# A change to a kernel

A Trainium2 kernel in Tile for eight cores. Each change is traced through the code before it is run; then its result is given, and at the end why.

## The inputs

From the reference program:

~~~python
kernel_name = 'mk_xattn_ffn_d1_seqx_r4_787368'
~~~

The reference program's inputs, by name, type and shape, before any split over the cores:

~~~text
x: bfloat16 [8, 512, 256]
ctx_1024: bfloat16 [8, 1601, 256]
L0_xattn_Wq: bfloat16 [256, 256]
L0_xattn_bq: bfloat16 [256]
L0_xattn_Wk: bfloat16 [256, 256]
L0_xattn_bk: bfloat16 [256]
L0_xattn_Wv: bfloat16 [256, 256]
L0_xattn_bv: bfloat16 [256]
L0_xattn_Wo: bfloat16 [256, 256]
L0_xattn_bo: bfloat16 [256]
L0_ffn_wq: bfloat16 [256, 256]
L0_ffn_wk: bfloat16 [256, 256]
L0_ffn_wv: bfloat16 [256, 256]
L0_ffn_wo: bfloat16 [256, 256]
L0_ffn_w_router: bfloat16 [256, 8]
L0_ffn_wg: bfloat16 [8, 256, 704]
L0_ffn_wu: bfloat16 [8, 256, 704]
L0_ffn_wd: bfloat16 [8, 704, 256]
L0_ffn_g1: bfloat16 [256]
L0_ffn_g2: bfloat16 [256]
~~~

## The kernel

This version passes the check below.

~~~python
import numpy as np
import ml_dtypes
from concourse import mybir
from concourse.kernels.custom_comms.mesh import tile_mesh_allgather_device
AF = mybir.ActivationFunctionType
ALU = mybir.AluOpType
AX = mybir.AxisListType
F32, BF, HF = mybir.dt.float32, mybir.dt.bfloat16, mybir.dt.float16
U32 = mybir.dt.uint32
NT, T = 4, 128
KV, NKV = 1601, 13
REM = KV - 12 * 128
E = 18
NE, HID = 8, 704
LIMIT = 3600.0
NH = NE * HID // 128
def input_shard_spec():
    b = (("core_a", "core_b", "hbm"), None, None)
    return {"x": b, "ctx_1024": b}
def tables():
    t = {}
    t["identb"] = np.eye(128).astype(ml_dtypes.bfloat16)
    inv = 1.0 / 10000.0 ** (np.arange(0, 16, 2, dtype=np.float32) / 16)
    fr = np.einsum("i,j->ij", np.arange(512, dtype=np.float32), inv.astype(np.float32))
    cosT = np.zeros((128, 512), np.float16)
    sinT = np.zeros((128, 512), np.float16)
    aug = np.zeros((128, 1), np.float32)
    for j in range(4):
        for d in range(16):
            cosT[32 * j + d] = np.cos(fr[:, d % 8])
            sinT[32 * j + d] = np.sin(fr[:, d % 8])
        aug[32 * j + 16] = 1.0
    t["cosT"], t["sinT"], t["aug"] = cosT, sinT, aug
    i = np.arange(128)
    up = np.where(i[None, :] > i[:, None], -1e30, 0.0)
    t["maskqk"] = up.astype(ml_dtypes.bfloat16)
    t["maskkq"] = np.tile(up.T, (1, 4)).astype(ml_dtypes.bfloat16)
    sel = np.zeros((128, 4), np.float32)
    for j in range(4):
        sel[32 * j:32 * j + 16, j] = 1.0
    t["sel"] = sel.astype(ml_dtypes.bfloat16)
    t["iota8"] = np.tile(np.arange(8, dtype=np.float32), (128, 1))
    return t
def kernel(tc, ins, outs):
    nc = tc.nc
    PE, V, A, G = nc.tensor, nc.vector, nc.scalar, nc.gpsimd
    out = outs[0]
    tab = tables()
    from contextlib import ExitStack
    with ExitStack() as st:
        cst = st.enter_context(tc.sbuf_pool(name="cst", bufs=1))
        wk1 = st.enter_context(tc.sbuf_pool(name="wk1", bufs=2))
        pbuf = st.enter_context(tc.sbuf_pool(name="pbuf", bufs=8))
        psS = st.enter_context(tc.psum_pool(name="psS", bufs=3))
        psO = st.enter_context(tc.psum_pool(name="psO", bufs=1))
        psM = st.enter_context(tc.psum_pool(name="psM", bufs=2))
        psW = st.enter_context(tc.psum_pool(name="psW", bufs=2))
        start = tc.sbuf_pool(name="start", bufs=1)
        startp = start.__enter__()
        EARLY = ("c_sb", "c_rem", "ctT", "xn", "xnT", "w_L0_xattn", "L0_xattn_Wk_T", "L0_xattn_Wq_T", "L0_xattn_Wv_T", "brow", "sqk", "sqq", "x_sb", "bob", "w_L0_ffn_wq", "w_L0_ffn_wk", "bvb")
        def sbt(name, shape, dt):
            return (startp if name.startswith(EARLY) else cst).tile(shape, dt, name=name)
        def const(name, q):
            a = tab[name]
            dt = {np.dtype(np.float32): F32, np.dtype(np.float16): HF, np.dtype(ml_dtypes.bfloat16): BF}[a.dtype]
            d = nc.inline_tensor(a, name="tab_" + name)
            s = sbt(name, list(a.shape), dt)
            q.dma_start(out=s[:], in_=d[:])
            return s
        def S_tile(shape=(128, 512), dt=F32):
            return psS.tile(list(shape), dt, name="S", tag="S")
        def M_tile(shape=(128, 512), dt=F32):
            return psM.tile(list(shape), dt, name="M", tag="M")
        def W_tile(shape=(128, 512), dt=F32):
            return psW.tile(list(shape), dt, name="W", tag="W")
        flip = [0]
        def X_tile(shape=(128, 512), dt=F32):
            flip[0] ^= 1
            return (M_tile if flip[0] else W_tile)(shape, dt)
        wsrc = {}
        def load_w(n, q, cols=256):
            s = sbt("w_" + n, [128, 2, cols], BF)
            q.dma_start(out=s[:], in_=ins[n][:, :].rearrange("(c p) o -> p c o", p=128))
            wsrc[n] = s
            return s
        brow = sbt("brow", [1, 2, 16, 32], BF)
        V.memset(brow[:], 0.0)
        V.memset(brow[:, 1, :, 16:17], 1.0)
        one1 = sbt("one1", [1, 1], BF)
        V.memset(one1[:], 1.0)
        qbd = [sbt(f"qbd{i}", [128, 4, 4, 128], HF) for i in range(2)]
        qbd2 = [sbt(f"qbs{i}", [128, 4, 4, 128], HF) for i in range(2)]
        wTs = {}
        for n in ("L0_xattn_Wk", "L0_xattn_Wq"):
            wTs[n] = sbt(n + "_T", [128, 2, 16, 32], BF)
            V.memset(wTs[n][:, :, :, 16:32], 0.0)
        V.memset(qbd[0][:], 0.0)
        mhalf = sbt("mhalf", [128, 4], F32)
        G.memset(mhalf[:], -0.5)
        Va = sbt("Va", [128, NKV, 16, E], BF)
        G.memset(Va[:, :, :, 16:18], 1.0)
        xsrc = ins["x"][0, :, :].rearrange("(t p) d -> p t d", p=128)
        csrc = ins["ctx_1024"][0, 0:1536, :].rearrange("(p n) d -> p n d", p=128)
        x_sb = sbt("x_sb", [128, NT, 256], BF)
        c_sb = sbt("c_sb", [128, 12, 256], BF)
        c_rem = sbt("c_rem", [REM, 256], BF)
        identb = const("identb", nc.sync)
        nc.scalar.dma_start(out=x_sb[:, 0, :], in_=xsrc[:, 0, :])
        nc.sync.dma_start(out=c_sb[:, 0:4, :], in_=csrc[:, 0:4, :])
        load_w("L0_xattn_Wk", nc.scalar)
        load_w("L0_xattn_Wq", nc.scalar)
        for bi, n in enumerate(("L0_xattn_bq", "L0_xattn_bk")):
            nc.gpsimd.dma_start(out=brow[:, bi, :, 0:16], in_=ins[n][:].rearrange("(o h d) -> o h d", o=1, d=16))
        nc.sync.dma_start(out=c_sb[:, 4:8, :], in_=csrc[:, 4:8, :])
        load_w("L0_xattn_Wv", nc.scalar)
        bvb = sbt("bvb", [128, 2, 256], BF)
        for k in range(2):
            nc.scalar.dma_start(out=bvb[:, k, :], in_=ins["L0_xattn_bv"][:].partition_broadcast(128))
        nc.sync.dma_start(out=c_sb[:, 8:12, :], in_=csrc[:, 8:12, :])
        nc.sync.dma_start(out=c_rem[:], in_=ins["ctx_1024"][0, 1536:KV, :])
        nc.sync.dma_start(out=x_sb[:, 1:NT, :], in_=xsrc[:, 1:NT, :])
        bob = sbt("bob", [128, 256], BF)
        nc.sync.dma_start(out=bob[:], in_=ins["L0_xattn_bo"][:].partition_broadcast(128))
        aug, sel = const("aug", nc.sync), const("sel", nc.sync)
        load_w("L0_xattn_Wo", nc.sync)
        fw = {n: load_w("L0_ffn_" + n, nc.sync) for n in ("wq", "wk", "wv", "wo")}
        cosT, sinT = const("cosT", nc.sync), const("sinT", nc.sync)
        maskqk, maskkq = const("maskqk", nc.sync), const("maskkq", nc.sync)
        iota8 = const("iota8", nc.sync)
        gcol = sbt("gcol", [128, 2, 2], BF)
        for k, n in enumerate(("L0_ffn_g1", "L0_ffn_g2")):
            nc.sync.dma_start(out=gcol[:, k, :], in_=ins[n][:].rearrange("(c p) -> p c", p=128))
        wr = load_w("L0_ffn_w_router", nc.sync, cols=8)
        wg = sbt("wg", [128, 2, NE, HID], BF)
        wu = sbt("wu", [128, 2, NE, HID], BF)
        gsrc = ins["L0_ffn_wg"][:, :, :].rearrange("e (c p) h -> p c e h", p=128)
        usrc = ins["L0_ffn_wu"][:, :, :].rearrange("e (c p) h -> p c e h", p=128)
        dsrc = ins["L0_ffn_wd"][:, :, :].rearrange("e h d -> (e h) d").rearrange("(k p) d -> p k d", p=128)
        for e in range(0, NE, 2):
            for c in range(2):
                nc.sync.dma_start(out=wg[:, c, e:e + 2, :], in_=gsrc[:, c, e:e + 2, :])
                nc.sync.dma_start(out=wu[:, c, e:e + 2, :], in_=usrc[:, c, e:e + 2, :])
        wgf = wg[:].rearrange("p c e h -> p c (e h)")
        wuf = wu[:].rearrange("p c e h -> p c (e h)")
        identh = sbt("identh", [128, 128], HF)
        identf = sbt("identf", [128, 128], F32)
        V.tensor_copy(out=identh[:], in_=identb[:])
        def wT(n, eng):
            src = wsrc[n]
            pt = X_tile((128, 2, 2, 128), BF)
            for ci in range(2):
                for oc in range(2):
                    PE.transpose(out=pt[:, ci, oc, :], in_=src[:, oc, ci * 128:(ci + 1) * 128], identity=identb[:])
            if n in wTs:
                d = wTs[n]
                dst = d[:, :, :, 0:16]
                srcv = pt[:].rearrange("p c o (h d) -> p c (o h) d", d=16)
            else:
                d = sbt(n + "_T", [128, 2, 256], BF)
                dst = d[:]
                srcv = pt[:].rearrange("p c o k -> p c (o k)")
            if eng is V:
                V.tensor_copy(out=dst, in_=srcv)
            else:
                A.copy(out=dst, in_=srcv)
            return d
        kT = sbt("kT", [128, 4, KV], HF)
        ctT = sbt("ctT", [128, 2, KV], BF)
        sqk = [sbt(f"sqk{i}", [128, 4, 512], BF) for i in range(2)]
        sqq = sbt("sqq", [128, 4, 512], BF)
        qT = sbt("qT", [128, 4, 512], HF)
        mv = sbt("mv", [128, NT, 2], F32)
        rs = sbt("rs", [128, NT], F32)
        rs2 = sbt("rs2", [128, NT], F32)
        xn = sbt("xn", [128, NT, 256], HF)
        def ctx_T(gi):
            if gi < 3:
                pt = X_tile((128, 2, 4, 128), BF)
                for n in range(4):
                    for c in range(2):
                        PE.transpose(out=pt[:, c, n, :], in_=c_sb[:, gi * 4 + n, c * 128:(c + 1) * 128], identity=identb[:])
                for c in range(2):
                    dst, src = ctT[:, c, gi * 512:(gi + 1) * 512], pt[:, c].rearrange("p n k -> p (n k)")
                    if c == 0:
                        A.copy(out=dst, in_=src)
                    else:
                        V.tensor_copy(out=dst, in_=src)
            else:
                pt = X_tile((128, 2, 128), BF)
                for c in range(2):
                    PE.transpose(out=pt[:, c, 0:REM], in_=c_rem[:, c * 128:(c + 1) * 128], identity=identb[0:REM, 0:REM])
                A.copy(out=ctT[:, :, 1536:KV], in_=pt[:, :, 0:REM])
        def k_proj(gi, g):
            w = 512 if gi < 3 else REM
            pk = X_tile()
            for c in range(2):
                PE.matmul(pk[:, 0:w], lhsT=wTs["L0_xattn_Wk"][:, c, g * 4:g * 4 + 4, :].rearrange("p h d -> p (h d)"),
                          rhs=ctT[:, c, gi * 512:gi * 512 + w], start=c == 0, stop=c == 1)
            V.tensor_scalar(out=kT[:, g, gi * 512:gi * 512 + w], in0=pk[:, 0:w], scalar1=bkf[:, g:g + 1],
                            scalar2=None, op0=ALU.add)
            ks = kT[:, g, gi * 512:gi * 512 + w]
            G.tensor_tensor(out=sqk[gi % 2][:, g, 0:w], in0=ks, in1=ks, op=ALU.mult)
        def v_proj(n0, nn):
            w = 128 if n0 < 12 else REM
            pv = X_tile((128, 2, 256))
            for k in range(nn):
                n = n0 + k
                for c in range(2):
                    PE.matmul(pv[0:w, k, :], lhsT=ctT[:, c, n * 128:n * 128 + w], rhs=wvT[:, c, :],
                              start=c == 0, stop=c == 1)
            V.tensor_tensor(out=Va[0:w, n0:n0 + nn, :, 0:16],
                            in0=pv[0:w, 0:nn, :].rearrange("p n (h d) -> p n h d", d=16),
                            in1=bvb[0:w, 0:nn, :].rearrange("p n (h d) -> p n h d", d=16), op=ALU.add)
        def stats(src):
            s6 = wk1.tile([128, 6], F32, name="s6")
            V.bn_stats(out=s6[:], in_=src)
            return s6
        def x_norm(t0, t1):
            for t in range(t0, t1):
                s6 = stats(x_sb[:, t, :])
                V.bn_aggr(out=mv[:, t, :], in_=s6[:])
            V.tensor_scalar(out=rs[:, t0:t1], in0=mv[:, t0:t1, 1], scalar1=1e-5, scalar2=None, op0=ALU.add)
            G.tensor_tensor(out=rs2[:, t0:t1], in0=rs[:, t0:t1], in1=mhalf[:, 0:t1 - t0], op=ALU.pow)
            for t in range(t0, t1):
                V.tensor_scalar(out=xn[:, t, :], in0=x_sb[:, t, :], scalar1=mv[:, t, 0:1], scalar2=rs2[:, t:t + 1],
                                op0=ALU.subtract, op1=ALU.mult)
        def q_proj(t):
            pt = X_tile((128, 2, 128), HF)
            for c in range(2):
                PE.transpose(out=pt[:, c, :], in_=xn[:, t, c * 128:(c + 1) * 128], identity=identh[:])
            xnT = wk1.tile([128, 2, 128], HF, name="xnT")
            V.tensor_copy(out=xnT[:], in_=pt[:])
            pq = X_tile((128, 4, 128))
            for g in range(4):
                for c in range(2):
                    PE.matmul(pq[:, g, :], lhsT=wTs["L0_xattn_Wq"][:, c, g * 4:g * 4 + 4, :].rearrange("p h d -> p (h d)"),
                              rhs=xnT[:, c, :], start=c == 0, stop=c == 1)
            q1 = wk1.tile([128, 4, 128], F32, name="q1", bufs=1)
            V.tensor_tensor(out=q1[:], in0=pq[:], in1=bqf.unsqueeze(2).to_broadcast([128, 4, 128]), op=ALU.add)
            V.tensor_scalar(out=qT[:, :, t * 128:(t + 1) * 128], in0=q1[:], scalar1=0.25, scalar2=None, op0=ALU.mult)
        def q_blocks(t):
            for j in range(4):
                r = slice(32 * j, 32 * j + 32)
                V.tensor_copy(out=qbd[t % 2][r, :, j, :], in_=qT[r, :, t * 128:(t + 1) * 128])
        oaccs, mids = {}, {}
        UN = [(g, n) for n in range(NKV) for g in range(4)]
        def xattn(t, oacc=None):
            if t > 0:
                q_blocks(t)
            if oacc is None:
                oacc = psO.tile([128, 16, E], F32, name="oacc")
                oaccs[t] = oacc
            qb = qbd[t % 2]
            def pv(ui, P, w):
                g, n = UN[ui]
                for j in range(4):
                    PE.matmul(oacc[:, g * 4 + j, :], lhsT=P[0:w, j * 128:(j + 1) * 128], rhs=Va[0:w, n, g * 4 + j, :],
                              start=ui == 0 and j == 0, stop=ui == len(UN) - 1 and j == 3, skip_group_check=True)
            prev = []
            for ui, (g, n) in enumerate(UN):
                w = 128 if n < 12 else REM
                S = S_tile()
                PE.matmul(S[0:w, :], lhsT=kT[:, g, n * 128:n * 128 + w], rhs=qb[:, g, :, :].rearrange("p j q -> p (j q)"),
                          start=True, stop=True)
                P = pbuf.tile([128, 512], BF, name="P", tag="P")
                A.activation(out=P[0:w], in_=S[0:w], func=AF.Exp)
                prev.append((ui, P, w))
                if len(prev) > 2:
                    pv(*prev.pop(0))
                yield
            for p in prev:
                pv(*p)
            yield
        x_norm(0, 1)
        wkT = wT("L0_xattn_Wk", A)
        ctx_T(0)
        pb = X_tile((128, 2, 4))
        for bi in range(2):
            for g in range(4):
                PE.matmul(pb[:, bi, g:g + 1], lhsT=brow[:, bi, g * 4:g * 4 + 4, :].rearrange("o h d -> o (h d)"), rhs=one1[:],
                          start=True, stop=True)
        biasf = sbt("biasf", [128, 2, 4], F32)
        V.tensor_copy(out=biasf[:], in_=pb[:])
        bqf, bkf = biasf[:, 0, :], biasf[:, 1, :]
        wqT = wT("L0_xattn_Wq", V)
        k_proj(0, 0)
        q_proj(0)
        q_blocks(0)
        for g in range(1, 4):
            k_proj(0, g)
        wvT = wT("L0_xattn_Wv", V)
        rope = {n: (sbt(n + "_p", [128, 2, 16, 32], BF), sbt(n + "_r", [128, 2, 16, 32], BF)) for n in ("wq", "wk")}
        def rope_w(n, sc):
            d, r = rope[n]
            G.memset(d[:, :, :, 16:32], 0.0)
            G.memset(r[:, :, :, 16:32], 0.0)
            for c in range(2):
                sv = fw[n][:, c, :].rearrange("p (h d) -> p h d", d=16)
                G.tensor_scalar(out=d[:, c, :, 0:16], in0=sv, scalar1=sc, scalar2=1.0, op0=ALU.mult, op1=ALU.mult)
                G.tensor_scalar(out=r[:, c, :, 0:8], in0=sv[:, :, 8:16], scalar1=-sc, scalar2=1.0, op0=ALU.mult, op1=ALU.mult)
                G.tensor_scalar(out=r[:, c, :, 8:16], in0=sv[:, :, 0:8], scalar1=sc, scalar2=1.0, op0=ALU.mult, op1=ALU.mult)
        Vs = sbt("Vs", [128, NT, 16, E], HF)
        kf = sbt("kf", [128, 4, 512], HF)
        Mt = [sbt(f"Mt{i}", [128, 4, 4, 32], HF) for i in range(2)]
        xpb = sbt("xpb", [128, NT, 256], F32)
        gf = sbt("gf", [128, 2, 2], F32)
        wrf = sbt("wrf", [128, 2, 8], F32)
        nk, nk2 = sbt("nk", [128, 4], F32), sbt("nk2", [128, 2], F32)
        V.memset(nk[:], 0.0)
        def k_norm(gi):
            nn, w = (4, 128) if gi < 3 else (1, REM)
            pn = X_tile((128, 4, 4, 4))
            for g in range(4):
                for n in range(nn):
                    PE.matmul(pn[0:w, g, n, :], lhsT=sqk[gi % 2][:, g, n * 128:n * 128 + w], rhs=sel[:], start=True, stop=True)
            V.tensor_reduce(out=nk[0:w, gi:gi + 1], in_=pn[0:w, :, 0:nn, :], axis=AX.XYZ, op=ALU.max)
        flag = sbt("flag", [1, 4], F32)
        flagi = sbt("flagi", [1, 1], mybir.dt.int32)
        def prep():
            v_proj(0, 2)
            yield
            v_proj(2, 2)
            yield
            for gi in range(1, 4):
                ctx_T(gi)
                yield
                for g in range(4):
                    k_proj(gi, g)
                    yield
                for n0 in ((gi * 4, gi * 4 + 2) if gi < 3 else (12,)):
                    v_proj(n0, 2 if gi < 3 else 1)
                    yield
                k_norm(gi)
                yield
                if gi == 1:
                    k_norm(0)
                    x_norm(1, NT)
                if gi < 3:
                    yield
                    q_proj(gi)
                else:
                    yield
                    q_proj(3)
            V.tensor_tensor(out=sqq[:], in0=qT[:], in1=qT[:], op=ALU.mult)
            yield
            V.memset(qbd[1][:], 0.0)
            G.tensor_copy(out=identf[:], in_=identb[:])
            pn2 = X_tile((128, 16, 4))
            for g in range(4):
                for t in range(NT):
                    PE.matmul(pn2[:, g * 4 + t, :], lhsT=sqq[:, g, t * 128:(t + 1) * 128], rhs=sel[:], start=True, stop=True)
            V.tensor_reduce(out=nk2[:, 1:2], in_=pn2[:].rearrange("p g j -> p (g j)"), axis=AX.X, op=ALU.max)
            yield
            V.tensor_reduce(out=nk2[:, 0:1], in_=nk[:], axis=AX.X, op=ALU.max)
            pf = X_tile((1, 2, 128))
            for k in range(2):
                PE.transpose(out=pf[0:1, k, :], in_=nk2[:, k:k + 1], identity=identf[:])
            V.tensor_reduce(out=flag[:, 0:2], in_=pf[0:1], axis=AX.X, op=ALU.max)
            V.tensor_tensor(out=flag[:, 2:3], in0=flag[:, 0:1], in1=flag[:, 1:2], op=ALU.mult)
            V.tensor_scalar(out=flagi[:], in0=flag[:, 2:3], scalar1=LIMIT, scalar2=None, op0=ALU.is_gt)
            yield
            woT_ = wT("L0_xattn_Wo", V)
            wTs["wo"] = woT_
            for m in qbd2:
                G.memset(m[:], 0.0)
            rope_w("wk", 1.0)
            yield
            rope_w("wq", 0.25)
            G.memset(Vs[:, :, :, 16:18], 1.0)
            for m in Mt:
                G.memset(m[:], 0.0)
            for t in range(NT):
                G.tensor_tensor(out=xpb[:, t, :], in0=x_sb[:, t, :], in1=bob[:], op=ALU.add)
            G.tensor_copy(out=gf[:], in_=gcol[:])
            G.tensor_copy(out=wrf[:], in_=wr[:])
            yield
        def weave(*streams):
            live = [[gen, n, 0] for gen, n in streams]
            while live:
                s_ = min(live, key=lambda r: (r[2] + 1) / r[1])
                s_[2] += 1
                try:
                    next(s_[0])
                except StopIteration:
                    live.remove(s_)
        weave((xattn(0), 53), (prep(), 33))
        woT = wTs["wo"]
        fv = nc.values_load(flagi[0:1, 0:1], min_val=0, max_val=1)
        with tc.If(fv > 0):
            for t in range(NT):
                q_blocks(t)
                M = Mt[t % 2]
                for g in range(4):
                    for j in range(4):
                        m4 = wk1.tile([128, 4], F32, name="m4")
                        for ci in range(4):
                            w = 512 if ci < 3 else REM
                            S = X_tile()
                            PE.matmul(S[:, 0:w], lhsT=qbd[t % 2][:, g, j, :], rhs=kT[:, g, ci * 512:ci * 512 + w], start=True, stop=True)
                            V.tensor_reduce(out=m4[:, ci:ci + 1], in_=S[:, 0:w], axis=AX.X, op=ALU.max)
                        V.tensor_reduce(out=M[:, g, j, 16:17], in_=m4[:], axis=AX.X, op=ALU.max, negate=True)
                pt = X_tile((128, 4, 128), HF)
                for g in range(4):
                    PE.transpose(out=pt[:, g, :], in_=M[:, g, :, :].rearrange("p j d -> p (j d)"), identity=identh[:])
                qs = qT[:, :, t * 128:(t + 1) * 128]
                V.tensor_tensor(out=qs, in0=qs, in1=pt[:], op=ALU.add)
            q_blocks(0)
            for _ in xattn(0, oaccs[0]):
                pass
        start.__exit__(None, None, None)
        abuf = st.enter_context(tc.sbuf_pool(name="abuf", bufs=3, reuse_waits="tile"))
        wd = abuf.tile([128, NH, 256], BF, name="wd", bufs=1)
        for e in range(0, NE, 2):
            nc.sync.dma_start(out=wd[:, e * 11 // 2:(e + 2) * 11 // 2, :], in_=dsrc[:, e * 11 // 2:(e + 2) * 11 // 2, :])
        def normalize_T(oacc):
            rec = wk1.tile([128, 16], F32, name="rec")
            V.reciprocal(out=rec[:], in_=oacc[:, :, 16])
            o = wk1.tile([128, 16, 16], HF, name="o")
            V.tensor_tensor(out=o[:], in0=oacc[:, :, 0:16], in1=rec[:].unsqueeze(2).to_broadcast([128, 16, 16]), op=ALU.mult)
            ov = o[:].rearrange("p h d -> p (h d)")
            pt = M_tile((128, 2, 128), HF)
            for c in range(2):
                PE.transpose(out=pt[:, c, :], in_=ov[:, c * 128:(c + 1) * 128], identity=identh[:])
            oT = wk1.tile([128, 2, 128], HF, name="oT")
            V.tensor_copy(out=oT[:], in_=pt[:])
            return oT
        def mid(t):
            oacc = oaccs[t]
            oT = normalize_T(oacc)
            yield
            px = M_tile((128, 256))
            for c in range(2):
                PE.matmul(px[:], lhsT=oT[:, c, :], rhs=woT[:, c, :], start=c == 0, stop=c == 1)
            x2 = wk1.tile([128, 256], F32, name="x2")
            V.tensor_tensor(out=x2[:], in0=px[:], in1=xpb[:, t, :], op=ALU.add)
            s6 = stats(x2[:])
            mv2 = wk1.tile([128, 2], F32, name="mv2")
            V.bn_aggr(out=mv2[:], in_=s6[:])
            tv = wk1.tile([128, 2], F32, name="tv")
            V.tensor_scalar(out=tv[:, 1:2], in0=mv2[:, 1:2], scalar1=1.0 + 1e-6, scalar2=1e-11, op0=ALU.mult, op1=ALU.add)
            V.tensor_scalar(out=tv[:, 0:1], in0=mv2[:, 1:2], scalar1=1e-5, scalar2=None, op0=ALU.add)
            rr = wk1.tile([128, 2], F32, name="rr")
            G.tensor_tensor(out=rr[:], in0=tv[:], in1=mhalf[:, 0:2], op=ALU.pow)
            xa = wk1.tile([128, 256], HF, name="xa")
            V.tensor_scalar(out=xa[:], in0=x2[:], scalar1=mv2[:, 0:1], scalar2=rr[:, 1:2], op0=ALU.subtract, op1=ALU.mult)
            xf = wk1.tile([128, 256], F32, name="xf")
            G.tensor_scalar(out=xf[:], in0=x2[:], scalar1=mv2[:, 0:1], scalar2=rr[:, 0:1], op0=ALU.subtract, op1=ALU.mult)
            yield
            pt = M_tile((128, 2, 128), HF)
            for c in range(2):
                PE.transpose(out=pt[:, c, :], in_=xa[:, c * 128:(c + 1) * 128], identity=identh[:])
            xaT = wk1.tile([128, 2, 128], HF, name="xaT")
            for c in range(2):
                V.tensor_scalar(out=xaT[:, c, :], in0=pt[:, c, :], scalar1=gf[:, 0, c:c + 1], scalar2=None, op0=ALU.mult)
            ts = slice(t * 128, (t + 1) * 128)
            cosb = cosT[:, ts].unsqueeze(1).to_broadcast([128, 4, 128])
            sinb = sinT[:, ts].unsqueeze(1).to_broadcast([128, 4, 128])
            res = {}
            for n in ("wk", "wq"):
                yield
                parts = []
                for k, tb in ((0, cosb), (1, sinb)):
                    yield
                    pq = M_tile((128, 4, 128))
                    for g in range(4):
                        for c in range(2):
                            PE.matmul(pq[:, g, :], lhsT=rope[n][k][:, c, g * 4:g * 4 + 4, :].rearrange("p h d -> p (h d)"),
                                      rhs=xaT[:, c, :], start=c == 0, stop=c == 1)
                    tt = wk1.tile([128, 4, 128], HF, name=f"rp_{n}{k}", bufs=1)
                    V.tensor_tensor(out=tt[:], in0=pq[:], in1=tb, op=ALU.mult)
                    parts.append(tt)
                if n == "wk":
                    V.scalar_tensor_tensor(out=kf[:, :, ts], in0=parts[0][:], scalar=aug[:], in1=parts[1][:], op0=ALU.add, op1=ALU.add)
                else:
                    qf = wk1.tile([128, 4, 128], HF, name="qf")
                    V.tensor_tensor(out=qf[:], in0=parts[0][:], in1=parts[1][:], op=ALU.add)
                    q2 = qbd2[t % 2]
                    for j in range(4):
                        r = slice(32 * j, 32 * j + 32)
                        if j < 2:
                            V.tensor_copy(out=q2[r, :, j, :], in_=qf[r])
                        else:
                            A.copy(out=q2[r, :, j, :], in_=qf[r])
            yield
            pv = M_tile((128, 256))
            for c in range(2):
                PE.matmul(pv[:], lhsT=xaT[:, c, :], rhs=fw["wv"][:, c, :], start=c == 0, stop=c == 1)
            V.tensor_copy(out=Vs[:, t, :, 0:16], in_=pv[:].rearrange("p (h d) -> p h d", d=16))
            W = (t + 1) * 128
            nu = max(1, 512 // W)
            M = Mt[t % 2]
            for h0 in range(0, 16, nu):
                if h0 % (2 * nu) == 0:
                    yield
                nn = min(nu, 16 - h0)
                S = M_tile()
                for u in range(nn):
                    PE.matmul(S[:, u * W + t * 128:(u + 1) * W], lhsT=identb[:], rhs=maskqk[:, 0:128],
                              start=u == 0, stop=False, skip_group_check=True)
                for u in range(nn):
                    g, j = divmod(h0 + u, 4)
                    PE.matmul(S[:, u * W:(u + 1) * W], lhsT=q2[:, g, j, :], rhs=kf[:, g, 0:W], start=False, stop=True,
                              skip_group_check=True)
                V.tensor_reduce(out=M[:].rearrange("p g j d -> p (g j) d")[:, h0:h0 + nn, 16],
                                in_=S[:, 0:nn * W].rearrange("p (u w) -> p u w", w=W),
                                axis=AX.X, op=ALU.max, negate=True)
            yield
            pt = M_tile((128, 4, 128), HF)
            for g in range(4):
                PE.transpose(out=pt[:, g, :], in_=M[:, g, :, :].rearrange("p j d -> p (j d)"), identity=identh[:])
            qa = wk1.tile([128, 4, 128], HF, name="qa")
            V.tensor_tensor(out=qa[:], in0=pt[:], in1=qf[:], op=ALU.add)
            for j in range(4):
                r = slice(32 * j, 32 * j + 32)
                if j < 2:
                    V.tensor_copy(out=q2[r, :, j, :], in_=qa[r])
                else:
                    A.copy(out=q2[r, :, j, :], in_=qa[r])
            o2 = psM.tile([128, 16, E], F32, name="M", tag="M")
            def pv2(kb, g, P, first, last):
                for j in range(4):
                    h = g * 4 + j
                    PE.matmul(o2[:, h, :], lhsT=P[:, j * 128:(j + 1) * 128], rhs=Vs[:, kb, h, :],
                              start=first and j == 0, stop=last and j == 3, skip_group_check=True)
            prev = []
            for kb in range(t, -1, -1):
                for g in range(4):
                    if g % 2 == 0:
                        yield
                    S = S_tile()
                    if kb == t:
                        PE.matmul(S[:], lhsT=identb[:], rhs=maskkq[:], start=True, stop=False, skip_group_check=True)
                    PE.matmul(S[:], lhsT=kf[:, g, kb * 128:(kb + 1) * 128], rhs=q2[:, g, :, :].rearrange("p j q -> p (j q)"),
                              start=kb != t, stop=True, skip_group_check=True)
                    P = pbuf.tile([128, 512], HF, name="P2", tag="P")
                    A.activation(out=P[:], in_=S[:], func=AF.Exp)
                    prev.append((kb, g, P, kb == t and g == 0, kb == 0 and g == 3))
                    if len(prev) > 2:
                        pv2(*prev.pop(0))
            yield
            for p in prev:
                pv2(*p)
            oT = normalize_T(o2)
            yield
            ph = M_tile((128, 256))
            for c in range(2):
                PE.matmul(ph[:], lhsT=oT[:, c, :], rhs=fw["wo"][:, c, :], start=c == 0, stop=c == 1)
            h_ = wk1.tile([128, 256], F32, name="h_")
            V.tensor_tensor(out=h_[:], in0=ph[:], in1=xf[:], op=ALU.add)
            junk = wk1.tile([128, 256], F32, name="junk", bufs=1)
            ss = wk1.tile([128, 1], F32, name="ss")
            V.scalar_tensor_tensor(out=junk[:], in0=h_[:], scalar=1.0, in1=h_[:], op0=ALU.mult, op1=ALU.mult, accum_out=ss[:])
            tv2 = wk1.tile([128, 1], F32, name="tv2")
            V.tensor_scalar(out=tv2[:], in0=ss[:], scalar1=1.0 / 256, scalar2=1e-6, op0=ALU.mult, op1=ALU.add)
            r2 = wk1.tile([128, 1], F32, name="r2")
            G.tensor_tensor(out=r2[:], in0=tv2[:], in1=mhalf[:, 0:1], op=ALU.pow)
            hm = wk1.tile([128, 256], F32, name="hm")
            V.tensor_scalar(out=hm[:], in0=h_[:], scalar1=r2[:], scalar2=None, op0=ALU.mult)
            acc = wk1.tile([128, 256], F32, name="acc0", bufs=4)
            G.tensor_tensor(out=acc[:], in0=h_[:], in1=x2[:], op=ALU.add)
            yield
            pt = M_tile((128, 2, 128), F32)
            for c in range(2):
                PE.transpose(out=pt[:, c, :], in_=hm[:, c * 128:(c + 1) * 128], identity=identf[:])
            hT = wk1.tile([128, 2, 128], HF, name="hT", bufs=4)
            hTf = wk1.tile([128, 2, 128], F32, name="hTf")
            for c in range(2):
                V.tensor_scalar(out=hTf[:, c, :], in0=pt[:, c, :], scalar1=gf[:, 1, c:c + 1], scalar2=None, op0=ALU.mult)
            V.tensor_copy(out=hT[:], in_=hTf[:])
            yield
            mids[t] = (hT, router(hTf), acc)
            yield
        def router(hTf):
            pl = M_tile((128, 8))
            for c in range(2):
                PE.matmul(pl[:], lhsT=hTf[:, c, :], rhs=wrf[:, c, :], start=c == 0, stop=c == 1)
            lg = wk1.tile([128, 8], F32, name="lg")
            V.tensor_copy(out=lg[:], in_=pl[:])
            top = wk1.tile([128, 8], F32, name="top")
            idx = wk1.tile([128, 8], U32, name="idx")
            V.max(out=top[:], in_=lg[:])
            V.max_index(out=idx[:], in_max=top[:], in_values=lg[:])
            df = wk1.tile([128, 1], F32, name="df")
            V.tensor_tensor(out=df[:], in0=top[:, 1:2], in1=top[:, 0:1], op=ALU.subtract)
            ex = wk1.tile([128, 1], F32, name="ex")
            A.activation(out=ex[:], in_=df[:], func=AF.Exp)
            idf = wk1.tile([128, 2], F32, name="idf")
            V.tensor_copy(out=idf[:], in_=idx[:, 0:2])
            den = wk1.tile([128, 1], F32, name="den")
            V.tensor_scalar(out=den[:], in0=ex[:], scalar1=2.0, scalar2=2.0, op0=ALU.mult, op1=ALU.add)
            w1 = wk1.tile([128, 1], F32, name="w1")
            V.reciprocal(out=w1[:], in_=den[:])
            w2 = wk1.tile([128, 1], F32, name="w2")
            V.tensor_tensor(out=w2[:], in0=ex[:], in1=w1[:], op=ALU.mult)
            ca = wk1.tile([128, 8], F32, name="ca")
            V.tensor_scalar(out=ca[:], in0=iota8[:], scalar1=idf[:, 0:1], scalar2=w1[:], op0=ALU.is_equal, op1=ALU.mult)
            cb = wk1.tile([128, 8], F32, name="cb")
            V.tensor_scalar(out=cb[:], in0=iota8[:], scalar1=idf[:, 1:2], scalar2=w2[:], op0=ALU.is_equal, op1=ALU.mult)
            cc = wk1.tile([128, 8], F32, name="cc", bufs=4)
            V.tensor_tensor(out=cc[:], in0=ca[:], in1=cb[:], op=ALU.add)
            return cc
        def moe(t, kind, tail=False):
            hT, cc, acc = mids[t]
            at = abuf.tile([128, NH, 128], BF, name="at", bufs=1)
            y = wk1.tile([128, 256], BF, name="y")
            def down(e, acc):
                pe_ = (M_tile if tail else W_tile)((128, 256))
                segs = []
                p = e * HID
                while p < (e + 1) * HID:
                    k = p // 128
                    q1 = min((e + 1) * HID, (k + 1) * 128)
                    segs.append((k, p - k * 128, q1 - k * 128))
                    p = q1
                for i, (k, a, b) in enumerate(segs):
                    PE.matmul(pe_[:], lhsT=at[a:b, k, :], rhs=wd[a:b, k, :], start=i == 0, stop=i == len(segs) - 1)
                acc2 = wk1.tile([128, 256], F32, name="acc") if e < 7 else y
                V.scalar_tensor_tensor(out=acc2[:], in0=pe_[:], scalar=cc[:, e:e + 1], in1=acc[:], op0=ALU.mult, op1=ALU.add)
                return acc2
            if kind == "silu":
                c2 = wk1.tile([128, 8], F32, name="c2")
                V.tensor_scalar(out=c2[:], in0=cc[:], scalar1=2.0, scalar2=None, op0=ALU.mult)
                cc = c2
            done = 0
            U = 2
            lag = 2 * U
            for k0 in range(0, NH, U):
                pp = (S_tile if tail and (k0 // U) % 2 else W_tile)((128, 2, 256))
                for s_, wsb in enumerate((wgf, wuf)):
                    for k in range(U):
                        kk = (k0 + k) * 128
                        for c in range(2):
                            PE.matmul(pp[:, s_, k * 128:(k + 1) * 128], lhsT=wsb[:, c, kk:kk + 128], rhs=hT[:, c, :], start=c == 0, stop=c == 1)
                th = abuf.tile([128, U * 128], BF, name="th")
                dst = at[:, k0:k0 + U, :].rearrange("p k t -> p (k t)")
                if kind == "silu":
                    A.activation(out=th[:], in_=pp[:, 0, :], func=AF.Silu)
                    V.tensor_tensor(out=dst, in0=th[:], in1=pp[:, 1, :], op=ALU.mult)
                else:
                    A.activation(out=th[:], in_=pp[:, 0, :], func=AF.Tanh, scale=0.5)
                    a1 = abuf.tile([128, U * 128], BF, name="a1")
                    if kind == "pool":
                        gs = abuf.tile([128, U * 128], BF, name="gs")
                        A.copy(out=gs[:], in_=pp[:, 0, :])
                        V.scalar_tensor_tensor(out=a1[:], in0=th[:], scalar=1.0, in1=pp[:, 1, :], op0=ALU.add, op1=ALU.mult)
                        G.tensor_tensor(out=dst, in0=a1[:], in1=gs[:], op=ALU.mult)
                    else:
                        V.scalar_tensor_tensor(out=a1[:], in0=th[:], scalar=1.0, in1=pp[:, 0, :], op0=ALU.add, op1=ALU.mult)
                        V.tensor_tensor(out=dst, in0=a1[:], in1=pp[:, 1, :], op=ALU.mult)
                yield
                while done < 7 and (k0 + U - lag) * 128 >= (done + 1) * HID:
                    acc = down(done, acc)
                    done += 1
                    yield
            while done < 8:
                acc = down(done, acc)
                done += 1
                yield
            every = wk1.tile([128, 8, 256], BF, name="every", bufs=1)
            tile_mesh_allgather_device(tc, every[:], y[:], "R p f -> S p R f", replica_groups=[list(range(8))])
            nc.sync.dma_start(out=out[:, t * 128:(t + 1) * 128, :].rearrange("r p f -> p r f"), in_=every[:])
            yield
        weave((xattn(1), 53), (mid(0), 24))
        weave((xattn(2), 53), (mid(1), 26), (moe(0, "dve"), 31))
        weave((xattn(3), 53), (mid(2), 28), (moe(1, "dve"), 31))
        weave((mid(3), 30), (moe(2, "pool"), 31))
        weave((moe(3, "silu", True), 20))
~~~

## The check

Each version is built for the chip and then run in the instruction-level simulator with its race detector on. The run must end, and the outputs must be finite and agree with the reference within bounds. A version can fail by a data race, a semaphore race, a deadlock, NaN or inf, wrong values, a read of memory that it has not written, or a refusal by the build. The simulator fills memory that was never written with NaN and refuses most reads of bytes that still belong to an earlier tile. Tile gives a tile its slot at its first write; tiles of one tag take their slots in the order in which the code first writes them, while other ready work may be reordered; a deadlock over slots is found when the kernel is built.

## Change 1, to the kernel above

~~~diff
--- before.py
+++ after.py
@@ -22,19 +22,14 @@
     t["identb"] = np.eye(128).astype(ml_dtypes.bfloat16)
     inv = 1.0 / 10000.0 ** (np.arange(0, 16, 2, dtype=np.float32) / 16)
     fr = np.einsum("i,j->ij", np.arange(512, dtype=np.float32), inv.astype(np.float32))
-    cosT = np.zeros((128, 512), np.float16)
-    sinT = np.zeros((128, 512), np.float16)
-    aug = np.zeros((128, 1), np.float32)
-    for j in range(4):
-        for d in range(16):
-            cosT[32 * j + d] = np.cos(fr[:, d % 8])
-            sinT[32 * j + d] = np.sin(fr[:, d % 8])
-        aug[32 * j + 16] = 1.0
-    t["cosT"], t["sinT"], t["aug"] = cosT, sinT, aug
+    cs = np.cos(fr).reshape(4, 128, 8).transpose(1, 0, 2)
+    sn = np.sin(fr).reshape(4, 128, 8).transpose(1, 0, 2)
+    cs, sn = np.concatenate([cs, cs], -1), np.concatenate([-sn, sn], -1)
+    t["rcos"] = np.stack([cs * 0.25, cs], 2).astype(np.float32)
+    t["rsin"] = np.stack([sn * 0.25, sn], 2).astype(np.float32)
     i = np.arange(128)
     up = np.where(i[None, :] > i[:, None], -1e30, 0.0)
     t["maskqk"] = up.astype(ml_dtypes.bfloat16)
-    t["maskkq"] = np.tile(up.T, (1, 4)).astype(ml_dtypes.bfloat16)
     sel = np.zeros((128, 4), np.float32)
     for j in range(4):
         sel[32 * j:32 * j + 16, j] = 1.0
@@ -57,7 +52,7 @@
         psW = st.enter_context(tc.psum_pool(name="psW", bufs=2))
         start = tc.sbuf_pool(name="start", bufs=1)
         startp = start.__enter__()
-        EARLY = ("c_sb", "c_rem", "ctT", "xn", "xnT", "w_L0_xattn", "L0_xattn_Wk_T", "L0_xattn_Wq_T", "L0_xattn_Wv_T", "brow", "sqk", "sqq", "x_sb", "bob", "w_L0_ffn_wq", "w_L0_ffn_wk", "bvb")
+        EARLY = ("c_sb", "c_rem", "ctT", "xn", "xnT", "w_L0_xattn", "L0_xattn_Wk_T", "L0_xattn_Wq_T", "L0_xattn_Wv_T", "brow", "sqk", "sqq", "x_sb", "bob", "bvb")
         def sbt(name, shape, dt):
             return (startp if name.startswith(EARLY) else cst).tile(shape, dt, name=name)
         def const(name, q):
@@ -121,11 +116,11 @@
         nc.sync.dma_start(out=x_sb[:, 1:NT, :], in_=xsrc[:, 1:NT, :])
         bob = sbt("bob", [128, 256], BF)
         nc.sync.dma_start(out=bob[:], in_=ins["L0_xattn_bo"][:].partition_broadcast(128))
-        aug, sel = const("aug", nc.sync), const("sel", nc.sync)
+        sel = const("sel", nc.sync)
         load_w("L0_xattn_Wo", nc.sync)
         fw = {n: load_w("L0_ffn_" + n, nc.sync) for n in ("wq", "wk", "wv", "wo")}
-        cosT, sinT = const("cosT", nc.sync), const("sinT", nc.sync)
-        maskqk, maskkq = const("maskqk", nc.sync), const("maskkq", nc.sync)
+        rcos, rsin = const("rcos", nc.sync), const("rsin", nc.sync)
+        maskqk = const("maskqk", nc.sync)
         iota8 = const("iota8", nc.sync)
         gcol = sbt("gcol", [128, 2, 2], BF)
         for k, n in enumerate(("L0_ffn_g1", "L0_ffn_g2")):
@@ -245,7 +240,7 @@
         oaccs, mids = {}, {}
         UN = [(g, n) for n in range(NKV) for g in range(4)]
         def xattn(t, oacc=None):
-            if t > 0:
+            if t > 1:
                 q_blocks(t)
             if oacc is None:
                 oacc = psO.tile([128, 16, E], F32, name="oacc")
@@ -289,19 +284,10 @@
         for g in range(1, 4):
             k_proj(0, g)
         wvT = wT("L0_xattn_Wv", V)
-        rope = {n: (sbt(n + "_p", [128, 2, 16, 32], BF), sbt(n + "_r", [128, 2, 16, 32], BF)) for n in ("wq", "wk")}
-        def rope_w(n, sc):
-            d, r = rope[n]
-            G.memset(d[:, :, :, 16:32], 0.0)
-            G.memset(r[:, :, :, 16:32], 0.0)
-            for c in range(2):
-                sv = fw[n][:, c, :].rearrange("p (h d) -> p h d", d=16)
-                G.tensor_scalar(out=d[:, c, :, 0:16], in0=sv, scalar1=sc, scalar2=1.0, op0=ALU.mult, op1=ALU.mult)
-                G.tensor_scalar(out=r[:, c, :, 0:8], in0=sv[:, :, 8:16], scalar1=-sc, scalar2=1.0, op0=ALU.mult, op1=ALU.mult)
-                G.tensor_scalar(out=r[:, c, :, 8:16], in0=sv[:, :, 0:8], scalar1=sc, scalar2=1.0, op0=ALU.mult, op1=ALU.mult)
         Vs = sbt("Vs", [128, NT, 16, E], HF)
         kf = sbt("kf", [128, 4, 512], HF)
-        Mt = [sbt(f"Mt{i}", [128, 4, 4, 32], HF) for i in range(2)]
+        qkp = [sbt(f"qkp{i}", [128, 32, 32], HF) for i in range(2)]
+        Mf = sbt("Mf", [128, 4, 4, 32], HF)
         xpb = sbt("xpb", [128, NT, 256], F32)
         gf = sbt("gf", [128, 2, 2], F32)
         wrf = sbt("wrf", [128, 2, 8], F32)
@@ -343,7 +329,8 @@
                     q_proj(3)
             V.tensor_tensor(out=sqq[:], in0=qT[:], in1=qT[:], op=ALU.mult)
             yield
-            V.memset(qbd[1][:], 0.0)
+            G.memset(qbd[1][:], 0.0)
+            q_blocks(1)
             G.tensor_copy(out=identf[:], in_=identb[:])
             pn2 = X_tile((128, 16, 4))
             for g in range(4):
@@ -361,14 +348,13 @@
             yield
             woT_ = wT("L0_xattn_Wo", V)
             wTs["wo"] = woT_
-            for m in qbd2:
+            for m in qbd2 + qkp:
                 G.memset(m[:], 0.0)
-            rope_w("wk", 1.0)
-            yield
-            rope_w("wq", 0.25)
+            for m in qkp:
+                G.memset(m[:, 16:32, 16:17], 1.0)
+            yield
             G.memset(Vs[:, :, :, 16:18], 1.0)
-            for m in Mt:
-                G.memset(m[:], 0.0)
+            G.memset(Mf[:], 0.0)
             for t in range(NT):
                 G.tensor_tensor(out=xpb[:, t, :], in0=x_sb[:, t, :], in1=bob[:], op=ALU.add)
             G.tensor_copy(out=gf[:], in_=gcol[:])
@@ -386,10 +372,10 @@
         weave((xattn(0), 53), (prep(), 33))
         woT = wTs["wo"]
         fv = nc.values_load(flagi[0:1, 0:1], min_val=0, max_val=1)
-        with tc.If(fv > 0):
+        with tc.If(fv > 0, preferred_fallthrough_block=False):
             for t in range(NT):
                 q_blocks(t)
-                M = Mt[t % 2]
+                M = Mf
                 for g in range(4):
                     for j in range(4):
                         m4 = wk1.tile([128, 4], F32, name="m4")
@@ -405,6 +391,7 @@
                 qs = qT[:, :, t * 128:(t + 1) * 128]
                 V.tensor_tensor(out=qs, in0=qs, in1=pt[:], op=ALU.add)
             q_blocks(0)
+            q_blocks(1)
             for _ in xattn(0, oaccs[0]):
                 pass
         start.__exit__(None, None, None)
@@ -453,34 +440,40 @@
             for c in range(2):
                 V.tensor_scalar(out=xaT[:, c, :], in0=pt[:, c, :], scalar1=gf[:, 0, c:c + 1], scalar2=None, op0=ALU.mult)
             ts = slice(t * 128, (t + 1) * 128)
-            cosb = cosT[:, ts].unsqueeze(1).to_broadcast([128, 4, 128])
-            sinb = sinT[:, ts].unsqueeze(1).to_broadcast([128, 4, 128])
-            res = {}
-            for n in ("wk", "wq"):
-                yield
-                parts = []
-                for k, tb in ((0, cosb), (1, sinb)):
-                    yield
-                    pq = M_tile((128, 4, 128))
-                    for g in range(4):
-                        for c in range(2):
-                            PE.matmul(pq[:, g, :], lhsT=rope[n][k][:, c, g * 4:g * 4 + 4, :].rearrange("p h d -> p (h d)"),
-                                      rhs=xaT[:, c, :], start=c == 0, stop=c == 1)
-                    tt = wk1.tile([128, 4, 128], HF, name=f"rp_{n}{k}", bufs=1)
-                    V.tensor_tensor(out=tt[:], in0=pq[:], in1=tb, op=ALU.mult)
-                    parts.append(tt)
-                if n == "wk":
-                    V.scalar_tensor_tensor(out=kf[:, :, ts], in0=parts[0][:], scalar=aug[:], in1=parts[1][:], op0=ALU.add, op1=ALU.add)
-                else:
-                    qf = wk1.tile([128, 4, 128], HF, name="qf")
-                    V.tensor_tensor(out=qf[:], in0=parts[0][:], in1=parts[1][:], op=ALU.add)
-                    q2 = qbd2[t % 2]
-                    for j in range(4):
-                        r = slice(32 * j, 32 * j + 32)
-                        if j < 2:
-                            V.tensor_copy(out=q2[r, :, j, :], in_=qf[r])
-                        else:
-                            A.copy(out=q2[r, :, j, :], in_=qf[r])
+            yield
+            pq = M_tile((128, 2, 16, 16))
+            for k, n in enumerate(("wq", "wk")):
+                for c in range(2):
+                    PE.matmul(pq[:, k].rearrange("p h d -> p (h d)"), lhsT=xaT[:, c, :], rhs=fw[n][:, c, :], start=c == 0, stop=c == 1)
+            r1 = wk1.tile([128, 2, 16, 16], F32, name="r1", bufs=1)
+            r2_ = wk1.tile([128, 2, 16, 16], F32, name="r2_", bufs=1)
+            V.tensor_tensor(out=r1[:], in0=pq[:], in1=rcos[:, t].unsqueeze(2).to_broadcast([128, 2, 16, 16]), op=ALU.mult)
+            for b_ in range(2):
+                d0, d1 = slice(8 * b_, 8 * b_ + 8), slice(8 - 8 * b_, 16 - 8 * b_)
+                V.tensor_tensor(out=r2_[:, :, :, d0], in0=pq[:, :, :, d1],
+                                in1=rsin[:, t, :, d0].unsqueeze(2).to_broadcast([128, 2, 16, 8]), op=ALU.mult)
+            qk = qkp[t % 2]
+            G.memset(qk[:, 0:16, 16:17], 0.0)
+            V.tensor_tensor(out=qk[:].rearrange("p (k h) d -> p k h d", k=2)[:, :, :, 0:16], in0=r1[:], in1=r2_[:], op=ALU.add)
+            yield
+            q2 = qbd2[t % 2]
+            def qk_T(pt, k):
+                for g in range(4):
+                    PE.transpose(out=pt[:, g, :], in_=qk[:, k * 16 + g * 4:k * 16 + g * 4 + 4, :].rearrange("p h d -> p (h d)"),
+                                 identity=identh[:])
+            def q_set():
+                pt = M_tile((128, 4, 128), HF)
+                qk_T(pt, 0)
+                for j in range(4):
+                    r = slice(32 * j, 32 * j + 32)
+                    if j < 2:
+                        V.tensor_copy(out=q2[r, :, j, :], in_=pt[r])
+                    else:
+                        A.copy(out=q2[r, :, j, :], in_=pt[r])
+            pt = M_tile((128, 4, 128), HF)
+            qk_T(pt, 1)
+            V.tensor_copy(out=kf[:, :, ts], in_=pt[:])
+            q_set()
             yield
             pv = M_tile((128, 256))
             for c in range(2):
@@ -488,7 +481,6 @@
             V.tensor_copy(out=Vs[:, t, :, 0:16], in_=pv[:].rearrange("p (h d) -> p h d", d=16))
             W = (t + 1) * 128
             nu = max(1, 512 // W)
-            M = Mt[t % 2]
             for h0 in range(0, 16, nu):
                 if h0 % (2 * nu) == 0:
                     yield
@@ -501,21 +493,11 @@
                     g, j = divmod(h0 + u, 4)
                     PE.matmul(S[:, u * W:(u + 1) * W], lhsT=q2[:, g, j, :], rhs=kf[:, g, 0:W], start=False, stop=True,
                               skip_group_check=True)
-                V.tensor_reduce(out=M[:].rearrange("p g j d -> p (g j) d")[:, h0:h0 + nn, 16],
+                V.tensor_reduce(out=qk[:, h0:h0 + nn, 16],
                                 in_=S[:, 0:nn * W].rearrange("p (u w) -> p u w", w=W),
                                 axis=AX.X, op=ALU.max, negate=True)
             yield
-            pt = M_tile((128, 4, 128), HF)
-            for g in range(4):
-                PE.transpose(out=pt[:, g, :], in_=M[:, g, :, :].rearrange("p j d -> p (j d)"), identity=identh[:])
-            qa = wk1.tile([128, 4, 128], HF, name="qa")
-            V.tensor_tensor(out=qa[:], in0=pt[:], in1=qf[:], op=ALU.add)
-            for j in range(4):
-                r = slice(32 * j, 32 * j + 32)
-                if j < 2:
-                    V.tensor_copy(out=q2[r, :, j, :], in_=qa[r])
-                else:
-                    A.copy(out=q2[r, :, j, :], in_=qa[r])
+            q_set()
             o2 = psM.tile([128, 16, E], F32, name="M", tag="M")
             def pv2(kb, g, P, first, last):
                 for j in range(4):
@@ -528,14 +510,15 @@
                     if g % 2 == 0:
                         yield
                     S = S_tile()
-                    if kb == t:
-                        PE.matmul(S[:], lhsT=identb[:], rhs=maskkq[:], start=True, stop=False, skip_group_check=True)
                     PE.matmul(S[:], lhsT=kf[:, g, kb * 128:(kb + 1) * 128], rhs=q2[:, g, :, :].rearrange("p j q -> p (j q)"),
-                              start=kb != t, stop=True, skip_group_check=True)
+                              start=True, stop=True)
                     P = pbuf.tile([128, 512], HF, name="P2", tag="P")
                     A.activation(out=P[:], in_=S[:], func=AF.Exp)
+                    if kb == t:
+                        G.affine_select(out=P[:].rearrange("p (j q) -> p j q", j=4), in_=P[:].rearrange("p (j q) -> p j q", j=4),
+                                        pattern=[[0, 4], [1, 128]], compare_op=ALU.is_ge, fill=0.0, base=0, channel_multiplier=-1)
                     prev.append((kb, g, P, kb == t and g == 0, kb == 0 and g == 3))
-                    if len(prev) > 2:
+                    if len(prev) > 3:
                         pv2(*prev.pop(0))
             yield
             for p in prev:
~~~

### Trace

1. The hunks in order.
- Tables: `cosT`, `sinT`, `aug`, `maskkq` go; `rcos`, `rsin` arrive.
- `EARLY` loses `w_L0_ffn_wq` and `w_L0_ffn_wk`, so both move to `cst`.
- The constant loads follow the tables.
- `xattn` calls `q_blocks` only for `t > 1`.
- `rope`, `rope_w` and `Mt` go; `qkp` (two [128,32,32] HF) and `Mf` arrive.
- `prep` clears `qbd[1]` on Pool and calls `q_blocks(1)`; its memsets now cover `qkp` and `Mf`.
- The `tc.If` takes a keyword, uses `Mf`, and gains `q_blocks(1)` after `q_blocks(0)`.
- `mid` projects with tokens on partitions, rotates there, then transposes (tag M).
- The row maximum goes into `qk`; `q_set` replaces the `qa` block.
- The causal mask becomes `affine_select` on `P` (tag P), with a lag of 3.

2. Do the tables have the shapes their readers index? `fr` is (512,8); `reshape(4, 128, 8).transpose(1, 0, 2)` gives [p,t,8], position t*128+p. The concatenation gives [128,4,16] and the stack on axis 2 gives [128,4,2,16] float32, which `const` maps to F32. `rcos[:, t]` is [128,2,16]; unsqueezed at 2 it broadcasts to [128,2,16,16], with three free dimensions. `rsin[:, t, :, d0]` goes to [128,2,16,8] likewise. No remaining line names `cosT`, `sinT`, `aug`, `maskkq`, `rope` or `Mt`.

3. Space. `cst` gains two 1 KiB weights, two 512 B tables, 4 KiB of `qkp` and 1 KiB of `Mf`. It loses 8 KiB of `rope`, 2 KiB of `Mt`, and 3 KiB and more of tables. `wk1` loses four 1 KiB `rp_` tiles and the double-buffered `qf` and `qa`, and gains `r1` and `r2_` at 2 KiB each. The total shrinks. Moving `wq` and `wk` fits, since `mid` now reads `fw[n]` after `start.__exit__`; under `cst` those bytes stay theirs.

4. Does `xattn(1)` still get its queries? `q_proj(1)` runs in `prep` at gi=1, and the `sqq` line stands after all of them. Then come `G.memset(qbd[1][:], 0.0)` and `q_blocks(1)`. Four copies fill the diagonal blocks over the zeros, and Tile orders Pool's write before Vector's. In the `If`, t=0 and 2 use `qbd[0]`, t=1 and 3 use `qbd[1]`; the last trip leaves tile 3 there. `q_blocks(0)` and the added `q_blocks(1)` then rebuild both from the corrected `qT`. `xattn(2)` and `xattn(3)` still call it themselves. The skipped call loses nothing on either path.

5. `Mf` in that block: memset to zero in `prep`, only column 16 of each 32 is written, then transposed. One buffer for four trips costs waiting only, since trip t+1 rewrites after the transpose has read. The code of `tc.If` is not printed, so whether it takes `preferred_fallthrough_block` stays open; nothing printed contradicts it.

6. The projection bank. `pq` is 512 fp32, exactly one 2 KiB bank. The matmuls run k=0 c=0 start, k=0 c=1, k=1 c=0 start, k=1 c=1. The Trainium skill's PSUM page says a starting matmul clears the written bits of the whole bank, but not the data. When k=1 starts, the k=0 group has already finished, so no open sum is lost. Operands are `xaT` HF against BF weights, [128 x 128] by [128 x 256]: 256 columns each.

7. Is the rotation the old one? Old: half 0 is x0·cos − x1·sin, half 1 is x1·cos + x0·sin. New, b_=0: `d0`=0:8 and `d1`=8:16, times −sin; b_=1: `d0`=8:16 and `d1`=0:8, times +sin. The q slot k=0 has 0.25 in both tables and the k slot has 1. This agrees. The first two products read one PSUM input and one SBUF input; the final add reads two SBUF tiles, all starting at partition 0.

8. Augmented columns. `qkp` is zeroed, then `m[:, 16:32, 16:17]` is 1 for the keys. The rotation writes only columns 0:16. In each `mid`, `G.memset(qk[:, 0:16, 16:17], 0.0)` clears the query column, which still holds the maximum of t−2. Does the first `q_set` see zero? It follows that memset in code and reads those bytes, so Tile makes it wait. For t=0 the transposes put heads 4g..4g+3 on partitions 32j..32j+31; row 32j+16 of `kf` is 1, and `q2` gets 0 there. The maximum is therefore unshifted.

9. The second `q_set`. The reduces write `qk[:, h0:h0 + nn, 16]`: t=0 has W=128, nu=4, h0=0,4,8,12; t=3 has nu=1 over sixteen heads. Head h is q row h, matching g*4+j. Transposing again puts −max at row 32j+16, which multiplies the 1 in `kf`. The rewrite of `q2` comes after the reading matmuls. The HF rounding of the maximum is as it was in `Mt`.

10. M slots, two. `pq`, the key `pt`, the query `pt`, the value `pv` and each `S` are consumed without any needing a third live tile. `o2` first appears after the second `q_set`; it keeps one slot while `normalize_T(o2)` uses the other. The concurrent `moe` calls with `mid` use W. No cycle forms. Vector and Scalar both read the query `pt` in one bank; Tile serialises same-bank accesses by different engines, so this is not a collision.

11. P slots, eight. After its pop `xattn` keeps 2 tiles, and `mid` now keeps 3. At an allocation the peak is 2+3+1=6, or 7 before a momentary pop. Each older tile has its `pv` earlier in code, so a slot always returns.

12. The select. Partition is the key p, free dims are (j,q); the value is −p+q, kept when ≥0. So p=5 keeps q=5..127 and zeroes q=0..4. The old `up.T` masked exactly key > query. Only kb==t is selected, and `prev.append` with its matmul comes later, so Pool's write precedes PE's read. `P` is SBUF, legal for Pool.

13. Can the unmasked exponent overflow? S minus the visible maximum can be positive at future keys; HF overflows above exponent about 11.09. The inputs are layer-normalised and the head score carries 0.25, so ordinary weights give differences of a few units. The weights' scale is not printed. Even an infinity would be replaced by `fill=0.0`, not multiplied. The visible part has exponent near or below zero. This remains a small risk.

14. The score matmul now has `start=True, stop=True` over all 512 columns, so dropping the mask matmul leaves no stale bits.

15. Weighing. No certain fault stands. The riskiest new access is pv2's read of `P` after the in-place select; it is closed by the append following `affine_select` and Tile's dependency. The residual risks are the `tc.If` keyword and the overflow before selection. The forecast is that the version passes.

Verdict before the run: it passes the check (chance of passing: 86 in 100).

### Result

The version produced NaN or inf.

~~~text
concourse.bass_interp.WorkerFailure: Worker process crashed during simulation: 1 (exit code 1), 2 (exit code 1), 3 (exit code 1), 4 (exit code 1), 5 (exit code 1), 6 (exit code 1), 7 (exit code 1), 8 (exit code 1)
Worker 1 raised bass_rust.NonfiniteError: P2_2707 has 545 nonfinite elements, 0.83160400390625%
(The other workers' errors are in this exception's `raised`, and on stderr.)
~~~

## Trying a fix

Step 13 names this overflow but calls it a small risk: `P2_2707` has 545 nonfinite elements of 65536, 0.8316 percent. `A.activation` writes Exp of unmasked future keys into HF `P` before `G.affine_select`. A clamp at 8.0 bounds those exponents and leaves the visible ones, near or below zero, all unchanged.

~~~diff
--- before.py
+++ after.py
@@ -513,4 +513,6 @@
                     PE.matmul(S[:], lhsT=kf[:, g, kb * 128:(kb + 1) * 128], rhs=q2[:, g, :, :].rearrange("p j q -> p (j q)"),
                               start=True, stop=True)
+                    if kb == t:
+                        V.tensor_scalar(out=S[:], in0=S[:], scalar1=8.0, scalar2=None, op0=ALU.min)
                     P = pbuf.tile([128, 512], HF, name="P2", tag="P")
                     A.activation(out=P[:], in_=S[:], func=AF.Exp)
~~~

Exp of at most 8.0 is about 2981, below the HF limit, and the select then writes zero over future keys. Blocks with kb below t hold only visible keys. The clamp works in place on fp32 PSUM, takes no slot or space, and Tile orders it between the matmul and the activation. A later fault that the nonfinite error hid remains possible, but none was found. Chance of passing: 88 in 100.

The patched version passed the check.

The run confirms that bounding the exponents before `Exp` removes the nonfinite values; it does not test another bound, and the patched version was not run on a chip. The patch cures the fault and keeps the select after the exponential. It gives up a direct handover from the score matmul to `A.activation`: on `kb == t` tiles a Vector instruction now stands between them. No other place needs it.

## Why change 1 failed

The check's rule decides: a nonfinite value fails a version even if a later in-place select overwrites it. Before the change the `maskkq` matmul added -1e30 in `S` ahead of `Exp`.

On a chip only the checker objects: `fill=0.0` replaces exactly the future-key entries before `pv2` reads `P`, and the visible entries have exponents at or near zero or below (not run).

The trace in hindsight. Step 13 reached the place and weighed it too lightly, as "a small risk". It assumed "ordinary weights give differences of a few units", though neither the weights nor `L0_ffn_g1` were bounded by any printed line, and then that "Even an infinity would be replaced by `fill=0.0`, not multiplied". The second statement is sound for the output, but the check also fails a nonfinite value on the way.

The printed code showed the exposure: query 0 of tile 0 sees one key, so its subtracted maximum is that one score, while 127 hidden scores per head enter `Exp` unbounded into an HF tile. Step 15 then ranked this as residual.

Step 11 also miscounts: both streams pop down before yielding, so the peak in code order is 6 tiles, never 7. The `tc.If` keyword left open in step 5 stands unchanged in the patched version, which passed.

To carry over. When a causal mask moves from before an exponential to after it, check that the subtracted maximum, or a clamp before the exponential, also bounds the masked scores in the output's dtype: a later select does not stop an infinity from first being written and caught.
